# A change to a kernel

A Trainium2 kernel in raw Bass. Each change is traced through the code before it is run; then its result is given, and at the end why.

## The inputs

From the reference program:

~~~python
kernel_name = 'mk_conv_preact_d2_conv_nchw8_71512b'
_drawn_inputs = setup_inputs
def setup_inputs(seed: int = 0):
    np.random.seed(seed)
    _w = jnp.asarray
    def _rec_inputs():
        import jax
        import jax.numpy as jnp
        _gk = jax.random.key(seed)
        x = -9.629e-05 + 1 * jax.random.normal(jax.random.fold_in(_gk, 1), (8, 8, 1024, 1024), jnp.float32)
        return x
    x = _rec_inputs()
    def _L0_conv_setup():
        import jax, jax.numpy as jnp
        import numpy as np
        import math
        B, C_IN, C_OUT = (32, 8, 8)
        H, W = (1024, 1024)
        KH, KW = (3, 3)
        STRIDE = 1
        PAD = 1
        key = jax.random.key(seed)
        k1, k2, k3 = jax.random.split(key, 3)
        stdv = math.sqrt(1.0 / (C_IN * KH * KW))
        x = jax.random.normal(k1, (B, C_IN, H, W), dtype=jnp.float32)
        weight = jax.random.uniform(k2, (C_OUT, C_IN, KH, KW), dtype=jnp.float32, minval=-stdv, maxval=stdv)
        bias = jax.random.uniform(k3, (C_OUT,), dtype=jnp.float32, minval=-stdv, maxval=stdv)
        return {'input': x, 'weight': weight, 'bias': bias}
    _L0_conv_all = _L0_conv_setup()
    _L0_conv_in = {k: v for k, v in _L0_conv_all.items() if k in ('weight', 'bias', )}
    del _L0_conv_all
    def _L1_conv_setup():
        import jax, jax.numpy as jnp
        import numpy as np
        key = jax.random.key(seed)
        k1, k2, k3 = jax.random.split(key, 3)
        x = jax.random.normal(k1, (16, 8, 1024, 1024), dtype=jnp.float32)
        weight = jax.random.normal(k2, (8, 8, 3, 3), dtype=jnp.float32) * 0.1
        bias = jax.random.normal(k3, (8,), dtype=jnp.float32) * 0.1
        return {'x': x, 'weight': weight, 'bias': bias}
    _L1_conv_all = _L1_conv_setup()
    _L1_conv_in = {k: v for k, v in _L1_conv_all.items() if k in ('weight', 'bias', )}
    del _L1_conv_all
    return {
        "x": x,
        "L0_conv_weight": _L0_conv_in["weight"],
        "L0_conv_bias": _L0_conv_in["bias"],
        "L1_conv_weight": _L1_conv_in["weight"],
        "L1_conv_bias": _L1_conv_in["bias"],
    }
def setup_inputs(seed=0):
    import zlib
    import numpy as np
    out = dict(_drawn_inputs(seed))
    spreads = {}
    factors = {}
    for name, (base, spread) in spreads.items():
        noise = np.random.default_rng([zlib.crc32(name.encode()), seed]).standard_normal(out[name].shape)
        drawn = base * np.exp(spread * noise) if base else spread * noise
        out[name] = jnp.asarray(drawn.astype(out[name].dtype))
    for name, factor in factors.items():
        out[name] = (out[name] * factor).astype(out[name].dtype)
    return out
~~~

## The kernel

This version passes the check below.

~~~python
from contextlib import ExitStack
import concourse.bass as bass
from concourse import mybir
F32 = mybir.dt.float32
ALU = mybir.AluOpType
ACT = mybir.ActivationFunctionType
AX_X = mybir.AxisListType.X
P = 128
CH = 8
IMAGES = 8
SIDE = 1024
GROUPS = 4
GROUP_CH = CH // GROUPS
GROUP_SIZE = GROUP_CH * SIDE * SIDE
EPS = 1e-5
BANK = 512
KW = 3
ROWS = P // CH
HALF = P // 2
TILE = P // 4
BLOCKS = SIDE // ROWS
UNITS = BLOCKS // 2
TRIP = 4
TRIPS = UNITS // TRIP
SLOTS = 2 * TRIP
LAST_SLOT = SLOTS - 1
PASSES = 2 * IMAGES
MAIN, ABOVE = range(2)
QUARTERS = P // TILE
HALVES = SIDE // BANK
RING = 4
KEPT = 8
KEPT_FROM = UNITS - KEPT
KEPT_ROWS = range(2 * KEPT_FROM - 1, BLOCKS - 1)
TURNS = (2 * UNITS - KEPT) // RING
assert KEPT % RING == 0
EVICTS = 3
FREE = 6
OF_MID, OF_BIAS = GROUPS, GROUPS + 1
STAT_ROWS = 256
STATS = CH * SIDE // STAT_ROWS
STAT_SLOTS = 4
STAT_PARTS = STAT_ROWS * SIDE // P // BANK
PER_GROUP = STATS * STAT_PARTS // GROUPS
PARTS = UNITS * 2 * HALVES
LATE = 2
LATE_PARTS = LATE * 2 * HALVES
SPLIT_AT = (0, PARTS - LATE_PARTS, PARTS)
SHARES = (1 - LATE / UNITS, LATE / UNITS)
STAT_UNITS = (list(range(0, 24, 2)) + [24, 25, 26, 27, 28, 30] + 4 * [UNITS] +
              [36, 38, 41, 43, 46, 48, 51, 53, 55, 57])
STAT_AHEAD = 2
assert len(STAT_UNITS) == STATS
MEETS = (((0, 0, 2, 0), (1, 1, 3, 0), (2, 2, 3, 0), (3, 3, 3, 0)), ((2, 0, 0, 2), (3, 0, 1, 1)))
BANDS = 2 * QUARTERS * sum(len(m) for m in MEETS)
def stat_at(g):
    return [i for i in range(STATS) if STAT_UNITS[i] == g]
def conv_preact_blocks(nc: bass.Bass, x: bass.AP, taps: bass.AP, bias_in: bass.AP,
                       group_sums: bass.AP, out: bass.AP):
    mid = nc.dram_tensor("mid_dram", (IMAGES, SIDE * CH, SIDE), F32).ap()
    x_rows = x.rearrange("n c h w -> (n c h) w")
    x_by_row = x.rearrange("n c h w -> h n c w")
    out_by_row = out.rearrange("n c h w -> h n c w")
    with ExitStack() as ctx:
        def sb(name, shape, dt=F32):
            return ctx.enter_context(nc.sbuf_tensor(name, shape, dt))
        def sem(name):
            return ctx.enter_context(nc.semaphore(name))
        x_tile = sb("x_tile", [P, SLOTS, SIDE + 2])
        out_tile = sb("out_tile", [P, RING, 2, SIDE])
        keep = sb("keep", [P, KEPT, 2, SIDE])
        stat_tile = sb("stat_tile", [P, STAT_SLOTS, STAT_PARTS * BANK])
        head = sb("head", [P, SIDE])
        pad_row = sb("pad_row", [P, SIDE])
        zeros = sb("zeros", [P, SIDE])
        one = sb("one", [P, TILE])
        ones = sb("ones", [P, SLOTS, 2])
        band = sb("band", [P, 2, 2, KW, TILE])
        ident = sb("ident", [P, 2, KW, TILE])
        is_first = sb("is_first", [P, 1])
        is_above = sb("is_above", [P, 1])
        of_layer = sb("of_layer", [P, 2])
        same_group = sb("same_group", [P, P])
        sum_parts = sb("sum_parts", [P, 2, P])
        taps_in = sb("taps_in", [P, KW * KW * CH])
        tap_sum = sb("tap_sum", [P, CH])
        sum_taps = sb("sum_taps", [P, P])
        bias_col = sb("bias_col", [P, 2])
        wts = sb("wts", [P, 2, KW, TILE])
        bias = sb("bias", [P, 1])
        bn_x = sb("bn_x", [P, STATS * STAT_PARTS, 6])
        bn_mid = sb("bn_mid", [P, PARTS, 6])
        average = sb("average", [P, P])
        own_group = sb("own_group", [P, GROUPS])
        mv_x = sb("mv_x", [P, GROUPS, 2])
        mv_mid = sb("mv_mid", [P, 2, 2])
        mean_x = sb("mean_x", [P, GROUPS])
        shift = sb("shift", [P, GROUPS])
        share_x = sb("share_x", [P, GROUPS])
        share_mid = sb("share_mid", [P, 2])
        var = sb("var", [P, GROUPS])
        root = sb("root", [P, GROUPS])
        rstd = sb("rstd", [P, GROUPS])
        newton = sb("newton", [P, GROUPS])
        picked = sb("picked", [P, 2, GROUPS])
        own_mean = sb("own_mean", [P, 1])
        own_rstd = sb("own_rstd", [P, 1])
        taken = sb("taken", [P, 1])
        above = sb("above", [P, 1])
        conv = ctx.enter_context(nc.psum_tensor("conv", [P, 2, 2, SIDE], F32))
        setup_loaded = sem("setup_loaded")
        SETUP = 16 * (BANDS + 4)
        bands_zeroed = sem("bands_zeroed")
        constants = sem("constants")
        CONSTANTS = 1 + 2 * QUARTERS + 2 + 2 + 2 + 1 + 2 * ROWS
        tap_sums = sem("tap_sums")
        rows_loaded = [sem(f"rows_loaded{s}") for s in range(SLOTS)]
        head_loaded, last_pad_loaded = sem("head_loaded"), sem("last_pad_loaded")
        last_row_loaded = sem("last_row_loaded")
        stored = [sem(f"stored{s}") for s in range(RING)]
        stat_loaded = [sem(f"stat_loaded{s}") for s in range(STAT_SLOTS)]
        stat_used = sem("stat_used")
        unit_begun, results_seen = sem("unit_begun"), sem("results_seen")
        sums_begun = sem("sums_begun")
        rows_wanted, rows_asked = sem("rows_wanted"), sem("rows_asked")
        half_added = [sem(f"half_added{i}") for i in range(2)]
        conv_done = sem("conv_done")
        second_taken = sem("second_taken")
        evicted, mid_taken = sem("evicted"), sem("mid_taken")
        mean_share, mean_summed = sem("mean_share"), sem("mean_summed")
        var_share, var_summed, var_read = sem("var_share"), sem("var_summed"), sem("var_read")
        root_done = sem("root_done")
        mean_known, above_known, pad_row_filled = sem("mean_known"), sem("above_known"), sem("pad_row_filled")
        taken_known, bias_summed = sem("taken_known"), sem("bias_summed")
        pads_written, wts_ready = sem("pads_written"), sem("wts_ready")
        chain = sem("chain")
        def units_through(n, g):
            return 2 * UNITS * n + (g + 1)
        def blocks_through(n, g):
            return 16 * (2 * TRIPS * n + (g // TRIP + 1))
        def stores_before(n, g):
            turn = g // RING if g < UNITS else (g - KEPT) // RING
            return 32 * (TURNS * n + (min(turn, KEPT_FROM // RING) if g < UNITS else turn))
        def is_kept(g):
            return KEPT_FROM <= g < UNITS
        def evicts_through(n, g, parts):
            return EVICTS * 2 * UNITS * n + (EVICTS * g + parts + FREE)
        block = ctx.enter_context(nc.Block())
        @block.sync
        def _(sp):
            def load_stat(n, i, used):
                s = i % STAT_SLOTS
                if used is not None:
                    sp.wait_ge(stat_used, used)
                    sp.sem_inc(rows_wanted)
                sp.dma_start(stat_tile[:, s],
                             x_rows[bass.ds((n * STATS + i) * STAT_ROWS, STAT_ROWS), :]
                             .rearrange("(p a) w -> p (a w)", p=P)).then_inc(stat_loaded[s], 16)
            def image(n):
                for i in range(STATS):
                    sp.wait_ge(conv_done, units_through(n, STAT_UNITS[i] - 1) if STAT_UNITS[i] else
                               2 * UNITS * n + 1)
                    sp.sem_inc(rows_wanted)
                    load_stat(n + 1, i, STATS * n + (STATS + i + 1 - STAT_SLOTS))
            for i in range(STAT_SLOTS):
                load_stat(0, i, None)
            for i in range(STAT_SLOTS, STATS):
                load_stat(0, i, i + 1 - STAT_SLOTS)
            with sp.Fori(0, IMAGES - 1) as n:
                image(n)
            for s in range(RING):
                sp.wait_ge(stored[s], stores_before(IMAGES - 1, 2 * UNITS + s))
        @block.gpsimd
        def _(pool):
            pool.memset(ident[:, :, :, :], 0.0)
            pool.memset(of_layer[:, :], 0.0)
            pool.memset(sum_taps[:, :], 0.0)
            pool.memset(average[:, :], 1.0 / P)
            pool.memset(is_first[:, :], 0.0)
            pool.memset(is_above[:, :], 0.0)
            pool.memset(one[:, :], 1.0).then_inc(constants, 1)
            made = [1]
            def alone(instruction):
                made[0] += 1
                instruction.then_inc(constants, 1)
                pool.wait_ge(constants, made[0])
            pool.wait_ge(constants, 1)
            for q in range(QUARTERS):
                part = slice(TILE * q, TILE * (q + 1))
                for kind, moved in ((MAIN, CH), (ABOVE, -3 * CH)):
                    alone(pool.affine_select(ident[part, kind, 1], one[part, :], [[-1, TILE]],
                                             ALU.is_equal, 0.0, moved, 1))
            part = slice(P - TILE, P)
            alone(pool.affine_select(is_first[part, :], one[part, 0:1], [[0, 1]],
                                     ALU.is_ge, 0.0, -3 * CH, 1))
            alone(pool.affine_select(is_above[part, :], one[part, 0:1], [[0, 1]],
                                     ALU.is_ge, 0.0, 3 * CH - 1, -1))
            for layer in range(2):
                part = slice(TILE * layer, TILE * (layer + 1))
                alone(pool.affine_select(of_layer[part, layer:layer + 1], one[part, 0:1], [[0, 1]],
                                         ALU.is_ge, 0.0, CH - 1, -1))
            pool.wait_ge(setup_loaded, SETUP)
            alone(pool.tensor_scalar(own_group[:, :], same_group[:, 0:CH:GROUP_CH],
                                     float(ROWS * GROUP_CH), 0.0, ALU.mult, ALU.add))
            for late in range(2):
                alone(pool.tensor_scalar(sum_parts[:, late], same_group[:, :], SHARES[late], 0.0,
                                         ALU.mult, ALU.add))
            pool.wait_ge(tap_sums, 2)
            for layer in range(2):
                part = slice(TILE * layer, TILE * layer + CH)
                for r in range(ROWS):
                    alone(pool.tensor_scalar(sum_taps[part, CH * r:CH * (r + 1)], tap_sum[part, :],
                                             -1.0, 0.0, ALU.mult, ALU.add))
            def store(n, g, i):
                layer, u = divmod(g, UNITS)
                row = ROWS * (2 * u + i)
                if layer == 0:
                    to = mid[bass.ds(n, 1), CH * row:CH * (row + ROWS), :].rearrange("n a w -> (n a) w")
                else:
                    to = out_by_row[row:row + ROWS, bass.ds(n, 1)].rearrange("r n c w -> r (n c) w")
                pool.wait_ge(evicted, evicts_through(n, g, EVICTS if i else 1))
                pool.sem_inc(results_seen)
                pool.dma_start(to, out_tile[:, g % RING, i]).then_inc(stored[g % RING], 16)
            with pool.Fori(0, IMAGES) as n:
                for g in range(2 * UNITS):
                    if g % UNITS == 0:
                        pool.wait_ge(wts_ready, 2 * n + (g // UNITS + 1))
                        pool.sem_inc(results_seen)
                        pool.tensor_scalar(pad_row[0:CH, :], zeros[0:CH, :], own_mean[0:CH, 0:1],
                                           None, ALU.add).then_inc(pad_row_filled, 1)
                    if not is_kept(g):
                        for i in range(2):
                            store(n, g, i)
        @block.scalar
        def _(act):
            act.dma_start(bias_col[:, :], bias_in).then_inc(setup_loaded, 16)
            act.dma_start(same_group[:, :], group_sums[:, 0, :]).then_inc(setup_loaded, 16)
            for layer in range(2):
                act.dma_start(taps_in[TILE * layer:TILE * layer + CH, :],
                              taps[layer].rearrange("c k t -> c (k t)")).then_inc(setup_loaded, 16)
            act.sem_inc(evicted, FREE)
            act.wait_ge(bands_zeroed, 1)
            def load_taps(layer, kind, start, met):
                r, lo, hi, tap = met
                act.dma_start(band[start + CH * r:start + CH * (r + 1), layer, kind, :,
                                   CH * lo:CH * (hi + 1)],
                              taps[layer, :, :, CH * tap:CH * (tap + hi - lo + 1)]) \
                   .then_inc(setup_loaded, 16)
            for layer in range(2):
                for q in range(QUARTERS):
                    for kind in (MAIN, ABOVE):
                        for met in MEETS[kind]:
                            load_taps(layer, kind, TILE * q, met)
            def rows_of(layer, n, first, rows):
                if layer == 0:
                    return x_by_row[first:first + rows, bass.ds(n, 1)].rearrange("r n c w -> r (n c) w")
                return mid[bass.ds(n, 1), CH * first:CH * (first + rows), :] \
                    .rearrange("n a w -> (n a) w")
            def load_block(layer, n, b):
                first = ROWS * b + 1
                rows = ROWS - 1 if b == BLOCKS - 1 else ROWS
                act.dma_start(x_tile[0:CH * rows, b % SLOTS, 1:SIDE + 1],
                             rows_of(layer, n, first, rows)).then_inc(rows_loaded[b % SLOTS], 16)
            def load_head(layer, n):
                act.dma_start(head[P - CH:P, :], rows_of(layer, n, 0, 1)).then_inc(head_loaded, 16)
            def load_last_pad(layer, n):
                act.wait_ge(pad_row_filled, 2 * n + (layer + 1))
                act.sem_inc(rows_asked)
                act.dma_start(x_tile[P - CH:P, LAST_SLOT, 1:SIDE + 1], pad_row[0:CH, :]) \
                    .then_inc(last_pad_loaded, 16)
            def load_kept(n, b):
                if b < 2 * KEPT_FROM:
                    rows = rows_of(1, n, ROWS * b + 1, ROWS - 1)
                else:
                    rows = keep[CH:P, b // 2 - KEPT_FROM, b % 2]
                act.dma_start(x_tile[0:P - CH, b % SLOTS, 1:SIDE + 1], rows) \
                   .then_inc(rows_loaded[b % SLOTS], 16)
            def load_last_row(b):
                act.dma_start(x_tile[P - CH:P, b % SLOTS, 1:SIDE + 1],
                              keep[0:CH, (b + 1) // 2 - KEPT_FROM, (b + 1) % 2]) \
                   .then_inc(last_row_loaded, 16)
            def kept_rows_at(g):
                blocks = (2 * (g + TRIP - 1 - UNITS) + 1, 2 * (g + TRIP - UNITS))
                return [b for b in blocks if b in KEPT_ROWS]
            def load_next(n, g, last_image):
                layer, u = divmod(g, UNITS)
                if g == UNITS:
                    for s in range(RING):
                        act.wait_ge(stored[s], stores_before(n, UNITS + s))
                        act.sem_inc(rows_asked)
                if g == UNITS - TRIP:
                    for s in range(RING):
                        act.wait_ge(stored[s], stores_before(n, UNITS - TRIP - RING + s))
                        act.sem_inc(rows_asked)
                if layer == 1 and u == 0 and not last_image:
                    load_head(0, n + 1)
                for b in kept_rows_at(g - 1):
                    if b == kept_rows_at(g - 1)[0]:
                        through = kept_rows_at(g - 1)[-1] - KEPT_ROWS[0] + 1
                        act.wait_ge(last_row_loaded, 16 * len(KEPT_ROWS) * n + 16 * through)
                        act.sem_inc(rows_asked)
                    load_kept(n, b)
                if layer == 0 and u == RING:
                    act.wait_ge(stored[0], stores_before(n, RING))
                    act.sem_inc(rows_asked)
                    load_head(1, n)
                def load(to, of):
                    at = g + to
                    if at // UNITS == 1 and 2 * (at % UNITS) + of in KEPT_ROWS:
                        load_last_row(2 * (at % UNITS) + of)
                    elif at // UNITS == 1 and 2 * (at % UNITS) + of == BLOCKS - 1:
                        load_kept(n, BLOCKS - 1)
                    elif at // UNITS < 2:
                        load_block(at // UNITS, n, 2 * (at % UNITS) + of)
                    elif not last_image:
                        load_block(0, n + 1, 2 * (at % UNITS) + of)
                if (g + TRIP - 1) % UNITS == UNITS - 1:
                    load_last_pad(layer, n)
                    load(TRIP, 0)
                    act.wait_ge(last_pad_loaded, 32 * n + 16 * (layer + 1))
                    act.sem_inc(rows_asked)
                    load(TRIP - 1, 1)
                else:
                    load(TRIP - 1, 1)
                    load(TRIP, 0)
            def evict(n, g, first_image, last_image):
                layer, u = divmod(g, UNITS)
                parity = g % 2
                to = keep[:, g - KEPT_FROM] if is_kept(g) else out_tile[:, g % RING]
                slot = g % RING
                act.wait_ge(conv_done, units_through(n, g))
                if (g >= RING or not first_image) and not is_kept(g):
                    act.wait_ge(stored[slot], stores_before(n, g))
                if layer == 0 and RING <= u < KEPT_FROM:
                    act.wait_ge(mid_taken, UNITS * n + (u - RING + 1))
                if layer == 1 and u < RING:
                    act.wait_ge(mid_taken, UNITS * n + (KEPT_FROM + u - RING + 1))
                act.activation(to[:, 0], conv[:, parity, 0], ACT.Identity,
                               bias=bias[:, 0:1]).then_inc(evicted, 1)
                if layer == 0 and u >= UNITS - LATE:
                    act.wait_ge(second_taken, LATE * n + (u - (UNITS - LATE) + 1))
                act.activation(to[HALF:P, 1], conv[0:HALF, parity, 1], ACT.Identity,
                               bias=bias[0:HALF, 0:1]).then_inc(evicted, 1)
                act.activation(to[0:HALF, 1], conv[HALF:P, parity, 1], ACT.Identity,
                               bias=bias[HALF:P, 0:1]).then_inc(evicted, 1)
                load_next(n, g, last_image)
            def begin(n, layer):
                p = 2 * n + layer
                act.wait_ge(mean_known, p + 1)
                act.activation(x_tile[:, :, 0:SIDE + 2:SIDE + 1], ones[:, :, :], ACT.Identity,
                               scale=own_mean[:, 0:1])
                act.wait_ge(var_read, p + 1)
                columns = 1 if layer else GROUPS
                act.activation(root[:, 0:columns], var[:, 0:columns], ACT.Sqrt).then_inc(root_done, 1)
                part = slice(P - TILE, P)
                act.wait_ge(above_known, p + 1)
                act.sem_inc(rows_asked)
                act.wait_ge(head_loaded, 16 * (p + 1))
                act.activation(x_tile[part, LAST_SLOT, 1:SIDE + 1], head[part, :], ACT.Identity,
                               bias=above[part, 0:1], scale=is_first[part, 0:1]) \
                   .then_inc(pads_written, 1)
                act.wait_ge(wts_ready, p + 1)
            def image(n, first_image=False, last_image=False):
                for layer in range(2):
                    begin(n, layer)
                    for u in range(UNITS):
                        evict(n, layer * UNITS + u, first_image, last_image)
            load_head(0, 0)
            for b in range(LAST_SLOT):
                load_block(0, 0, b)
            image(0, first_image=True)
            with act.Fori(1, IMAGES - 1) as n:
                image(n)
            image(IMAGES - 1, last_image=True)
        @block.tensor
        def _(pe):
            def sums(p):
                pe.wait_ge(evicted, EVICTS * UNITS * p + (FREE - EVICTS))
                pe.wait_ge(mean_share, p + 1)
                pe.sem_inc(unit_begun)
                nc.tensor.matmul(conv[:, 0, 0, 0:GROUPS], average[:, :], mv_x[:, :, 0], start=True,
                                 stop=True)
                for late in range(2):
                    last = nc.tensor.matmul(conv[:, 0, 0, OF_MID:OF_MID + 1], sum_parts[:, late],
                                            mv_mid[:, late, 0:1], start=(late == 0),
                                            stop=(late == 1))
                last.then_inc(mean_summed, 1)
                pe.wait_ge(var_share, p + 1)
                pe.sem_inc(unit_begun)
                nc.tensor.matmul(conv[:, 0, 0, 0:GROUPS], average[:, :], share_x[:, :], start=True,
                                 stop=True)
                for late in range(2):
                    last = nc.tensor.matmul(conv[:, 0, 0, OF_MID:OF_MID + 1], sum_parts[:, late],
                                            share_mid[:, late:late + 1], start=(late == 0),
                                            stop=(late == 1))
                last.then_inc(var_summed, 1)
                pe.wait_ge(taken_known, p + 1)
                pe.sem_inc(unit_begun)
                nc.tensor.matmul(conv[:, 0, 0, OF_BIAS:OF_BIAS + 1], sum_taps[:, :], taken[:, :], start=True,
                                 stop=True).then_inc(bias_summed, 1)
            def rows_of(first, rows, slot, c, kw):
                at = c * BANK + kw
                return x_tile[first:first + rows, slot, at:at + BANK]
            def columns_of(parity, i, quarter, c):
                column = TILE * ((quarter + 2 * i) % 4)
                return conv[column:column + TILE, parity, i, c * BANK:(c + 1) * BANK]
            def add(parity, j, i, c, kw):
                first, end = c == 0 and kw == 0, c == 1 and kw == KW - 1
                slot = 2 * j + i
                for q in range(QUARTERS):
                    part = slice(TILE * q, TILE * (q + 1))
                    nc.tensor.matmul(columns_of(parity, i, q, c), wts[part, MAIN, kw],
                                     rows_of(TILE * q, TILE, slot, c, kw), start=first, stop=end)
                for q in range(QUARTERS):
                    above = (q - 1) % QUARTERS
                    part = slice(TILE * above, TILE * (above + 1))
                    last = nc.tensor.matmul(columns_of(parity, i, q, 1 - c), wts[part, ABOVE, kw],
                                            rows_of(TILE * above, TILE,
                                                    slot if q else (slot - 1) % SLOTS, 1 - c, kw),
                                            start=first, stop=end)
                return last
            def convolve(p, t, j):
                parity = j % 2
                for i in range(2):
                    pe.wait_ge(rows_loaded[2 * j + i], 16 * (TRIPS * p + t) + 16)
                pe.wait_ge(evicted, EVICTS * (UNITS * p + TRIP * t) + (EVICTS * (j - 1) + FREE))
                pe.sem_inc(unit_begun)
                for kw in range(KW):
                    for i in range(2):
                        last = add(parity, j, i, 0, kw)
                        if kw == KW - 1:
                            last.then_inc(half_added[i], 1)
                for kw in range(KW):
                    for i in range(2):
                        if kw == 0:
                            pe.wait_ge(half_added[i], UNITS * p + TRIP * t + (j + 1))
                            pe.sem_inc(unit_begun)
                        last = add(parity, j, i, 1, kw)
                last.then_inc(conv_done, 1)
            pe.wait_ge(setup_loaded, SETUP)
            pe.wait_ge(constants, CONSTANTS)
            with pe.Fori(0, PASSES) as p:
                sums(p)
                pe.wait_ge(pads_written, p + 1)
                pe.wait_ge(wts_ready, p + 1)
                pe.sem_inc(unit_begun)
                with pe.Fori(0, TRIPS) as t:
                    for j in range(TRIP):
                        convolve(p, t, j)
        @block.vector
        def _(dve):
            AT_START, FOR_IMAGE = 1, 21
            begun, steps = [0], [0]
            def after_all(instruction):
                steps[0] += 1
                return instruction.then_inc(chain, 1)
            def wait_for_all():
                dve.wait_ge(chain, begun[0] + steps[0])
            def take_x(n, i, turn):
                s = i % STAT_SLOTS
                dve.wait_ge(stat_loaded[s], 16 * (n * (STATS // STAT_SLOTS) + turn))
                for q in range(STAT_PARTS):
                    last = dve.bn_stats(bn_x[:, i * STAT_PARTS + q, :],
                                        stat_tile[:, s, q * BANK:(q + 1) * BANK])
                last.then_inc(stat_used, 1)
            def take_mid(n, u):
                of = keep[:, u - KEPT_FROM] if is_kept(u) else out_tile[:, u % RING]
                for i in range(2):
                    dve.wait_ge(evicted, evicts_through(n, u, EVICTS if i else 1))
                    for h in range(HALVES):
                        last = dve.bn_stats(bn_mid[:, (2 * u + i) * HALVES + h, :],
                                            of[:, i, h * BANK:(h + 1) * BANK])
                last.then_inc(mid_taken, 1)
            def take_mid_late(n, u):
                dve.wait_ge(conv_done, units_through(n, u))
                for i in (1, 0):
                    if i == 0:
                        last.then_inc(second_taken, 1)
                        dve.wait_ge(evicted, evicts_through(n, u, 1))
                    for h in range(HALVES):
                        last = dve.bn_stats(bn_mid[:, (2 * u + i) * HALVES + h, :],
                                            conv[:, u % 2, i, h * BANK:(h + 1) * BANK])
                last.then_inc(mid_taken, 1)
            def aggregate_mid(late):
                return dve.bn_aggr(mv_mid[:, late, :], bn_mid[:, SPLIT_AT[late]:SPLIT_AT[late + 1], :]
                                   .rearrange("p a b -> p (a b)"))
            def aggregate_x():
                for g in range(GROUPS):
                    last = dve.bn_aggr(mv_x[:, g, :], bn_x[:, g * PER_GROUP:(g + 1) * PER_GROUP, :]
                                       .rearrange("p a b -> p (a b)"))
                return last
            def var_shares_x():
                after_all(dve.tensor_copy(mean_x[:, :], conv[:, 0, 0, 0:GROUPS]))
                wait_for_all()
                after_all(dve.tensor_tensor(shift[:, :], mv_x[:, :, 0], mean_x[:, :], ALU.subtract))
                wait_for_all()
                after_all(dve.tensor_tensor(shift[:, :], shift[:, :], shift[:, :], ALU.mult))
                wait_for_all()
                dve.tensor_tensor(share_x[:, :], shift[:, :], mv_x[:, :, 1], ALU.add) \
                   .then_inc(var_share, 1)
                after_all(dve.tensor_tensor(picked[:, 0], own_group[:, :], mean_x[:, :], ALU.mult))
                wait_for_all()
                after_all(dve.tensor_reduce(own_mean[:, :], picked[:, 0], AX_X, ALU.add))
                wait_for_all()
                dve.sem_inc(mean_known)
            def var_shares_mid():
                after_all(dve.tensor_copy(own_mean[:, :], conv[:, 0, 0, OF_MID:OF_MID + 1]))
                wait_for_all()
                dve.sem_inc(mean_known)
                after_all(dve.tensor_scalar(shift[:, 0:2], mv_mid[:, :, 0], own_mean[:, 0:1], None,
                                            ALU.subtract))
                wait_for_all()
                after_all(dve.tensor_tensor(shift[:, 0:2], shift[:, 0:2], shift[:, 0:2], ALU.mult))
                wait_for_all()
                dve.tensor_tensor(share_mid[:, :], shift[:, 0:2], mv_mid[:, :, 1], ALU.add) \
                   .then_inc(var_share, 1)
            def sums_of(n, layer):
                p = 2 * n + layer
                dve.wait_ge(mean_summed, p + 1)
                if layer:
                    var_shares_mid()
                else:
                    var_shares_x()
                dve.tensor_tensor(above[:, :], own_mean[:, :], is_above[:, :], ALU.mult) \
                   .then_inc(above_known, 1)
                first = OF_MID if layer else 0
                columns = 1 if layer else GROUPS
                dve.wait_ge(var_summed, p + 1)
                dve.tensor_scalar(var[:, 0:columns], conv[:, 0, 0, first:first + columns], EPS, None,
                                  ALU.add).then_inc(var_read, 1)
                dve.wait_ge(root_done, p + 1)
                after_all(dve.reciprocal(rstd[:, :], root[:, :]))
                wait_for_all()
                after_all(dve.tensor_tensor(newton[:, :], rstd[:, :], rstd[:, :], ALU.mult))
                wait_for_all()
                after_all(dve.tensor_tensor(newton[:, :], newton[:, :], var[:, :], ALU.mult))
                wait_for_all()
                after_all(dve.tensor_scalar(newton[:, :], newton[:, :], -0.5, 1.5, ALU.mult, ALU.add))
                wait_for_all()
                if layer:
                    after_all(dve.tensor_tensor(own_rstd[:, :], rstd[:, 0:1], newton[:, 0:1], ALU.mult))
                else:
                    after_all(dve.tensor_tensor(rstd[:, :], rstd[:, :], newton[:, :], ALU.mult))
                    wait_for_all()
                    after_all(dve.tensor_tensor(picked[:, 1], own_group[:, :], rstd[:, :], ALU.mult))
                    wait_for_all()
                    after_all(dve.tensor_reduce(own_rstd[:, :], picked[:, 1], AX_X, ALU.add))
                wait_for_all()
                dve.scalar_tensor_tensor(taken[:, :], own_mean[:, :], own_rstd[:, 0:1],
                                         of_layer[:, layer:layer + 1], ALU.mult, ALU.mult) \
                   .then_inc(taken_known, 1)
                dve.scalar_tensor_tensor(wts[:, :, :, :], band[:, layer], own_rstd[:, 0:1],
                                         ident[:, :, :, :], ALU.mult, ALU.add)
                dve.wait_ge(bias_summed, p + 1)
                dve.tensor_scalar(bias[:, :], conv[:, 0, 0, OF_BIAS:OF_BIAS + 1],
                                  bias_col[:, layer:layer + 1], None, ALU.add).then_inc(wts_ready, 1)
            def image(n, last_image):
                begun[0] = FOR_IMAGE * n + AT_START
                steps[0] = 0
                sums_of(n, 0)
                for g in range(2 * UNITS):
                    if g < UNITS - LATE:
                        take_mid(n, g)
                    elif g < UNITS:
                        if g == UNITS - LATE:
                            dve.wait_ge(mid_taken, UNITS * n + (UNITS - LATE))
                            dve.sem_inc(sums_begun)
                            aggregate_mid(0)
                        take_mid_late(n, g)
                    if g == UNITS - 1:
                        dve.wait_ge(mid_taken, UNITS * n + UNITS)
                        dve.sem_inc(sums_begun)
                        after_all(aggregate_mid(1))
                        wait_for_all()
                        dve.tensor_tensor(mv_mid[:, 1, 0:1], mv_mid[:, 1, 0:1], bias[:, :], ALU.add) \
                           .then_inc(mean_share, 1)
                        sums_of(n, 1)
                    if not last_image:
                        for i in stat_at(g - STAT_AHEAD):
                            take_x(n + 1, i, i // STAT_SLOTS + 1)
                            if i == STATS - 1:
                                dve.wait_ge(stat_used, STATS * n + 2 * STATS)
                                dve.sem_inc(sums_begun)
                                aggregate_x().then_inc(mean_share, 1)
                assert steps[0] == FOR_IMAGE, steps
            dve.memset(head[:, :], 0.0)
            dve.memset(mv_mid[:, :, :], 0.0)
            dve.memset(share_mid[:, :], 0.0)
            dve.memset(root[:, :], 1.0)
            dve.memset(var[:, :], 1.0)
            after_all(dve.memset(band[:, :, :, :, :], 0.0))
            wait_for_all()
            dve.engine_nop().then_inc(bands_zeroed, 1)
            dve.memset(zeros[:, :], 0.0)
            dve.memset(ones[:, :, :], 1.0)
            with dve.Fori(0, STATS // STAT_SLOTS - 1) as k:
                for s in range(STAT_SLOTS):
                    dve.wait_ge(stat_loaded[s], 16 * (k + 1))
                    for q in range(STAT_PARTS):
                        last = dve.bn_stats(
                            bn_x[:, bass.ds(k * (STAT_SLOTS * STAT_PARTS) + (s * STAT_PARTS + q), 1), :]
                            .rearrange("p a b -> p (a b)"),
                            stat_tile[:, s, q * BANK:(q + 1) * BANK])
                    last.then_inc(stat_used, 1)
            dve.wait_ge(setup_loaded, SETUP)
            for layer in range(2):
                part = slice(TILE * layer, TILE * layer + CH)
                dve.tensor_reduce(tap_sum[part, :],
                                  taps_in[part, :].rearrange("p (k c) -> p c k", c=CH), AX_X, ALU.add) \
                   .then_inc(tap_sums, 1)
            for i in range(STATS - STAT_SLOTS, STATS):
                take_x(0, i, STATS // STAT_SLOTS)
            dve.wait_ge(stat_used, STATS)
            dve.sem_inc(sums_begun)
            aggregate_x().then_inc(mean_share, 1)
            dve.wait_ge(constants, CONSTANTS)
            with dve.Fori(0, IMAGES - 1) as n:
                image(n, False)
            image(IMAGES - 1, True)
def _taps(weight, np):
    return np.transpose(np.asarray(weight)[:, :, ::-1, :], (1, 3, 2, 0)).reshape(CH, KW, -1)
def _group_sums(np):
    channel, row = np.arange(P) % CH, np.arange(P) // CH
    same = (channel[:, None] // GROUP_CH) == (channel[None, :] // GROUP_CH)
    inner = (row >= 1) & (row <= ROWS - 2)
    parts = (same / (ROWS * GROUP_CH), same * inner[:, None] / GROUP_SIZE,
             same * (row == 0)[:, None] / GROUP_SIZE,
             same * (row == ROWS - 1)[:, None] / GROUP_SIZE)
    return np.ascontiguousarray(np.stack(parts, axis=1), dtype=np.float32)
def kernel(x, L0_conv_weight, L0_conv_bias, L1_conv_weight, L1_conv_bias):
    import numpy as np
    import concourse.bacc as bacc
    from concourse.bass_utils import run_bass_kernel_spmd
    biases = np.stack([np.asarray(L0_conv_bias), np.asarray(L1_conv_bias)], axis=1)
    arrays = {
        "x_dram": np.ascontiguousarray(x),
        "taps_dram": np.ascontiguousarray(np.stack([_taps(L0_conv_weight, np),
                                                    _taps(L1_conv_weight, np)])),
        "bias_dram": np.ascontiguousarray(np.tile(biases, (ROWS, 1))),
        "group_sums_dram": _group_sums(np),
    }
    nc = bacc.Bacc("TRN2", target_bir_lowering=False, num_devices=1)
    args = [nc.dram_tensor(name, a.shape, mybir.dt.from_np(a.dtype), kind="ExternalInput").ap()
            for name, a in arrays.items()]
    out = nc.dram_tensor("out_dram", (IMAGES, CH, SIDE, SIDE), F32, kind="ExternalOutput").ap()
    conv_preact_blocks(nc, *args, out)
    result = run_bass_kernel_spmd(nc, [arrays], core_ids=[0])
    return result.results[0]["out_dram"]
~~~

## The check

Each version is built for the chip and then run in the instruction-level simulator with its race detector on. The run must end, and the outputs must be finite and agree with the reference within bounds. A version can fail by a data race, a semaphore race, a deadlock, NaN or inf, wrong values, a read of memory that it has not written, or a refusal by the build. The simulator fills memory that was never written with NaN and refuses most reads of bytes that still belong to an earlier tile. The race detector takes semaphore waits and drains, with what follows from them, as order. Queue order serves between TensorE's matmuls and transposes, except in the row-tile case below; on another engine it does not order a compute instruction's write after an earlier compute instruction's read, whatever the distance. It also counts as data races, when nothing orders them, two engines on one PSUM bank and 32-partition quadrant, reads included; two matmuls from different row tiles of one tiling mode into one bank and quadrant; and two Pool instructions in which different Q7 cores both read or both write the same 16 partitions, the cores being counted from each operand's start partition. A wait on an engine's compute instruction covers its earlier compute instructions. Most reads of SBUF or PSUM bytes last written under another tensor's name are refused, padding included.

## Change 1, to the kernel above

~~~diff
--- before.py
+++ after.py
@@ -47,8 +47,8 @@
 LATE_PARTS = LATE * 2 * HALVES
 SPLIT_AT = (0, PARTS - LATE_PARTS, PARTS)
 SHARES = (1 - LATE / UNITS, LATE / UNITS)
-STAT_UNITS = (list(range(0, 24, 2)) + [24, 25, 26, 27, 28, 30] + 4 * [UNITS] +
-              [36, 38, 41, 43, 46, 48, 51, 53, 55, 57])
+STAT_UNITS = (list(range(1, 24, 2)) + [25, 27, 29] + 4 * [UNITS] +
+              [35, 37, 38, 40, 42, 44, 45, 47, 49, 51, 53, 55, 57])
 STAT_AHEAD = 2
 assert len(STAT_UNITS) == STATS
 MEETS = (((0, 0, 2, 0), (1, 1, 3, 0), (2, 2, 3, 0), (3, 3, 3, 0)), ((2, 0, 0, 2), (3, 0, 1, 1)))
@@ -122,7 +122,7 @@
         stat_used = sem("stat_used")
         unit_begun, results_seen = sem("unit_begun"), sem("results_seen")
         sums_begun = sem("sums_begun")
-        rows_wanted, rows_asked = sem("rows_wanted"), sem("rows_asked")
+        rows_wanted, stats_asked = sem("rows_wanted"), sem("stats_asked")
         half_added = [sem(f"half_added{i}") for i in range(2)]
         conv_done = sem("conv_done")
         second_taken = sem("second_taken")
@@ -156,18 +156,94 @@
                 sp.dma_start(stat_tile[:, s],
                              x_rows[bass.ds((n * STATS + i) * STAT_ROWS, STAT_ROWS), :]
                              .rearrange("(p a) w -> p (a w)", p=P)).then_inc(stat_loaded[s], 16)
-            def image(n):
-                for i in range(STATS):
-                    sp.wait_ge(conv_done, units_through(n, STAT_UNITS[i] - 1) if STAT_UNITS[i] else
-                               2 * UNITS * n + 1)
+            def rows_of(layer, n, first, rows):
+                if layer == 0:
+                    return x_by_row[first:first + rows, bass.ds(n, 1)].rearrange("r n c w -> r (n c) w")
+                return mid[bass.ds(n, 1), CH * first:CH * (first + rows), :] \
+                    .rearrange("n a w -> (n a) w")
+            def load_block(layer, n, b):
+                first = ROWS * b + 1
+                rows = ROWS - 1 if b == BLOCKS - 1 else ROWS
+                sp.dma_start(x_tile[0:CH * rows, b % SLOTS, 1:SIDE + 1],
+                             rows_of(layer, n, first, rows)).then_inc(rows_loaded[b % SLOTS], 16)
+            def load_head(layer, n):
+                sp.dma_start(head[P - CH:P, :], rows_of(layer, n, 0, 1)).then_inc(head_loaded, 16)
+            def load_last_pad(layer, n):
+                sp.wait_ge(pad_row_filled, 2 * n + (layer + 1))
+                sp.sem_inc(rows_wanted)
+                sp.dma_start(x_tile[P - CH:P, LAST_SLOT, 1:SIDE + 1], pad_row[0:CH, :]) \
+                    .then_inc(last_pad_loaded, 16)
+            def load_kept(n, b):
+                if b < 2 * KEPT_FROM:
+                    rows = rows_of(1, n, ROWS * b + 1, ROWS - 1)
+                else:
+                    rows = keep[CH:P, b // 2 - KEPT_FROM, b % 2]
+                sp.dma_start(x_tile[0:P - CH, b % SLOTS, 1:SIDE + 1], rows) \
+                  .then_inc(rows_loaded[b % SLOTS], 16)
+            def load_last_row(b):
+                sp.dma_start(x_tile[P - CH:P, b % SLOTS, 1:SIDE + 1],
+                             keep[0:CH, (b + 1) // 2 - KEPT_FROM, (b + 1) % 2]) \
+                  .then_inc(last_row_loaded, 16)
+            def kept_rows_at(g):
+                blocks = (2 * (g + TRIP - 1 - UNITS) + 1, 2 * (g + TRIP - UNITS))
+                return [b for b in blocks if b in KEPT_ROWS]
+            def load_next(n, g, last_image):
+                layer, u = divmod(g, UNITS)
+                if g == UNITS:
+                    for s in range(RING):
+                        sp.wait_ge(stored[s], stores_before(n, UNITS + s))
+                        sp.sem_inc(rows_wanted)
+                if g == UNITS - TRIP:
+                    for s in range(RING):
+                        sp.wait_ge(stored[s], stores_before(n, UNITS - TRIP - RING + s))
+                        sp.sem_inc(rows_wanted)
+                if layer == 1 and u == 0 and not last_image:
+                    load_head(0, n + 1)
+                if layer == 0 and u == RING:
+                    sp.wait_ge(stored[0], stores_before(n, RING))
                     sp.sem_inc(rows_wanted)
-                    load_stat(n + 1, i, STATS * n + (STATS + i + 1 - STAT_SLOTS))
+                    load_head(1, n)
+                def load(to, of):
+                    at = g + to
+                    if at // UNITS == 1 and 2 * (at % UNITS) + of in KEPT_ROWS:
+                        load_last_row(2 * (at % UNITS) + of)
+                    elif at // UNITS == 1 and 2 * (at % UNITS) + of == BLOCKS - 1:
+                        load_kept(n, BLOCKS - 1)
+                    elif at // UNITS < 2:
+                        load_block(at // UNITS, n, 2 * (at % UNITS) + of)
+                    elif not last_image:
+                        load_block(0, n + 1, 2 * (at % UNITS) + of)
+                if (g + TRIP - 1) % UNITS == UNITS - 1:
+                    load_last_pad(layer, n)
+                    load(TRIP, 0)
+                    sp.wait_ge(last_pad_loaded, 32 * n + 16 * (layer + 1))
+                    sp.sem_inc(rows_wanted)
+                    load(TRIP - 1, 1)
+                else:
+                    load(TRIP - 1, 1)
+                    load(TRIP, 0)
+                if kept_rows_at(g):
+                    through = kept_rows_at(g)[-1] - KEPT_ROWS[0] + 1
+                    sp.wait_ge(last_row_loaded, 16 * len(KEPT_ROWS) * n + 16 * through)
+                    sp.sem_inc(rows_wanted)
+                    for b in kept_rows_at(g):
+                        load_kept(n, b)
+            def image(n, last_image):
+                for g in range(2 * UNITS):
+                    sp.wait_ge(conv_done, units_through(n, g))
+                    sp.sem_inc(rows_wanted)
+                    load_next(n, g, last_image)
             for i in range(STAT_SLOTS):
                 load_stat(0, i, None)
             for i in range(STAT_SLOTS, STATS):
                 load_stat(0, i, i + 1 - STAT_SLOTS)
+                if i == STATS - STAT_SLOTS:
+                    load_head(0, 0)
+                    for b in range(LAST_SLOT):
+                        load_block(0, 0, b)
             with sp.Fori(0, IMAGES - 1) as n:
-                image(n)
+                image(n, False)
+            image(IMAGES - 1, True)
             for s in range(RING):
                 sp.wait_ge(stored[s], stores_before(IMAGES - 1, 2 * UNITS + s))
         @block.gpsimd
@@ -251,78 +327,13 @@
                     for kind in (MAIN, ABOVE):
                         for met in MEETS[kind]:
                             load_taps(layer, kind, TILE * q, met)
-            def rows_of(layer, n, first, rows):
-                if layer == 0:
-                    return x_by_row[first:first + rows, bass.ds(n, 1)].rearrange("r n c w -> r (n c) w")
-                return mid[bass.ds(n, 1), CH * first:CH * (first + rows), :] \
-                    .rearrange("n a w -> (n a) w")
-            def load_block(layer, n, b):
-                first = ROWS * b + 1
-                rows = ROWS - 1 if b == BLOCKS - 1 else ROWS
-                act.dma_start(x_tile[0:CH * rows, b % SLOTS, 1:SIDE + 1],
-                             rows_of(layer, n, first, rows)).then_inc(rows_loaded[b % SLOTS], 16)
-            def load_head(layer, n):
-                act.dma_start(head[P - CH:P, :], rows_of(layer, n, 0, 1)).then_inc(head_loaded, 16)
-            def load_last_pad(layer, n):
-                act.wait_ge(pad_row_filled, 2 * n + (layer + 1))
-                act.sem_inc(rows_asked)
-                act.dma_start(x_tile[P - CH:P, LAST_SLOT, 1:SIDE + 1], pad_row[0:CH, :]) \
-                    .then_inc(last_pad_loaded, 16)
-            def load_kept(n, b):
-                if b < 2 * KEPT_FROM:
-                    rows = rows_of(1, n, ROWS * b + 1, ROWS - 1)
-                else:
-                    rows = keep[CH:P, b // 2 - KEPT_FROM, b % 2]
-                act.dma_start(x_tile[0:P - CH, b % SLOTS, 1:SIDE + 1], rows) \
-                   .then_inc(rows_loaded[b % SLOTS], 16)
-            def load_last_row(b):
-                act.dma_start(x_tile[P - CH:P, b % SLOTS, 1:SIDE + 1],
-                              keep[0:CH, (b + 1) // 2 - KEPT_FROM, (b + 1) % 2]) \
-                   .then_inc(last_row_loaded, 16)
-            def kept_rows_at(g):
-                blocks = (2 * (g + TRIP - 1 - UNITS) + 1, 2 * (g + TRIP - UNITS))
-                return [b for b in blocks if b in KEPT_ROWS]
-            def load_next(n, g, last_image):
-                layer, u = divmod(g, UNITS)
-                if g == UNITS:
-                    for s in range(RING):
-                        act.wait_ge(stored[s], stores_before(n, UNITS + s))
-                        act.sem_inc(rows_asked)
-                if g == UNITS - TRIP:
-                    for s in range(RING):
-                        act.wait_ge(stored[s], stores_before(n, UNITS - TRIP - RING + s))
-                        act.sem_inc(rows_asked)
-                if layer == 1 and u == 0 and not last_image:
-                    load_head(0, n + 1)
-                for b in kept_rows_at(g - 1):
-                    if b == kept_rows_at(g - 1)[0]:
-                        through = kept_rows_at(g - 1)[-1] - KEPT_ROWS[0] + 1
-                        act.wait_ge(last_row_loaded, 16 * len(KEPT_ROWS) * n + 16 * through)
-                        act.sem_inc(rows_asked)
-                    load_kept(n, b)
-                if layer == 0 and u == RING:
-                    act.wait_ge(stored[0], stores_before(n, RING))
-                    act.sem_inc(rows_asked)
-                    load_head(1, n)
-                def load(to, of):
-                    at = g + to
-                    if at // UNITS == 1 and 2 * (at % UNITS) + of in KEPT_ROWS:
-                        load_last_row(2 * (at % UNITS) + of)
-                    elif at // UNITS == 1 and 2 * (at % UNITS) + of == BLOCKS - 1:
-                        load_kept(n, BLOCKS - 1)
-                    elif at // UNITS < 2:
-                        load_block(at // UNITS, n, 2 * (at % UNITS) + of)
-                    elif not last_image:
-                        load_block(0, n + 1, 2 * (at % UNITS) + of)
-                if (g + TRIP - 1) % UNITS == UNITS - 1:
-                    load_last_pad(layer, n)
-                    load(TRIP, 0)
-                    act.wait_ge(last_pad_loaded, 32 * n + 16 * (layer + 1))
-                    act.sem_inc(rows_asked)
-                    load(TRIP - 1, 1)
-                else:
-                    load(TRIP - 1, 1)
-                    load(TRIP, 0)
+            def load_stat(n, i):
+                s = i % STAT_SLOTS
+                act.wait_ge(stat_used, STATS * n + (i + 1 - STAT_SLOTS))
+                act.sem_inc(stats_asked)
+                act.dma_start(stat_tile[:, s],
+                              x_rows[bass.ds((n * STATS + i) * STAT_ROWS, STAT_ROWS), :]
+                              .rearrange("(p a) w -> p (a w)", p=P)).then_inc(stat_loaded[s], 16)
             def evict(n, g, first_image, last_image):
                 layer, u = divmod(g, UNITS)
                 parity = g % 2
@@ -343,7 +354,9 @@
                                bias=bias[0:HALF, 0:1]).then_inc(evicted, 1)
                 act.activation(to[0:HALF, 1], conv[HALF:P, parity, 1], ACT.Identity,
                                bias=bias[HALF:P, 0:1]).then_inc(evicted, 1)
-                load_next(n, g, last_image)
+                if not last_image:
+                    for i in stat_at(g + 1):
+                        load_stat(n + 1, i)
             def begin(n, layer):
                 p = 2 * n + layer
                 act.wait_ge(mean_known, p + 1)
@@ -354,7 +367,7 @@
                 act.activation(root[:, 0:columns], var[:, 0:columns], ACT.Sqrt).then_inc(root_done, 1)
                 part = slice(P - TILE, P)
                 act.wait_ge(above_known, p + 1)
-                act.sem_inc(rows_asked)
+                act.sem_inc(stats_asked)
                 act.wait_ge(head_loaded, 16 * (p + 1))
                 act.activation(x_tile[part, LAST_SLOT, 1:SIDE + 1], head[part, :], ACT.Identity,
                                bias=above[part, 0:1], scale=is_first[part, 0:1]) \
@@ -365,9 +378,6 @@
                     begin(n, layer)
                     for u in range(UNITS):
                         evict(n, layer * UNITS + u, first_image, last_image)
-            load_head(0, 0)
-            for b in range(LAST_SLOT):
-                load_block(0, 0, b)
             image(0, first_image=True)
             with act.Fori(1, IMAGES - 1) as n:
                 image(n)
~~~

### Trace

1. The diff, hunk by hunk.
 - `STAT_UNITS` gets new entries; `STAT_AHEAD` stays 2.
 - The semaphore `rows_asked` becomes `stats_asked`.
 - The SP block gains `load_block`, `load_head`, `load_last_pad`, `load_kept`, `load_last_row` and `load_next` (`x_tile`, `head`, `pad_row`, `keep`, `mid`; `rows_loaded`, `head_loaded`, `last_pad_loaded`, `last_row_loaded`). It loses the per-image statistics loads. The load of the kept blocks moves from the start of the next `g` to the end of the same `g`.
 - The SP prologue issues `load_head(0, 0)` and seven blocks after statistics load 28, and a peeled `image(IMAGES - 1, True)` is added.
 - The ACT block loses the row loads and gains `load_stat(n, i)` (`stat_tile`, `stat_used`, `stat_loaded`), called at the end of `evict`.
 - `begin` increments `stats_asked`, and ACT's prologue loads go.

2. Constants: `BLOCKS` = 1024/16 = 64, `UNITS` = 32, `KEPT_FROM` = 24, `STATS` = 8192/256 = 32, `KEPT_ROWS` = 47..62. The new list has 12 (1,3,...,23) + 3 (25,27,29) + 4 (32,32,32,32) + 13 (35..57) = 32 entries, so the assert holds. Indices: i=0..11 are 1..23, i=12,13,14 are 25,27,29, i=15..18 are 32, i=19 is 35, i=31 is 57.

3. Prologue. Is `head` written by the DMA before `dve.memset(head[:, :], 0.0)` is done? ACT used to sit behind `bands_zeroed`; SP does not. At i=28 SP has waited `stat_used` >= 28+1-4 = 25. Those increments come from DVE `bn_stats` issued after the memset, and a wait on an engine's compute instruction covers its earlier compute instructions. Closed by `sp.wait_ge(stat_used, used)`. The seven `x_tile` blocks have no earlier access, since ACT writes only columns 0 and 1025 plus slot 7 in `begin`. SP does not stall either: DVE's `Fori` consumes loads 0..27 without needing rows.

4. Slot reuse under SP. At `g` SP waits `conv_done` >= 64n+g+1. `load(3, 1)` writes slot 2((g-1)%4)+1, whose last reader is unit g through the ABOVE matmuls; `load(4, 0)` writes slot 2(g%4), read last by unit g. At g=0: slots 7 and 0; at g=13: slots 1 and 2; at g=63: slots 5 and 6. Both are free once `conv_done` holds.
 Slot 7's first-row pad is written by ACT in `begin`. PE waits `pads_written` before unit 0, so block 7's load behind `conv_done` follows it. In the other direction, the last-pad DMA precedes block 63's DMA through `sp.wait_ge(last_pad_loaded, ...)`. PE then waits `rows_loaded[7]`, and ACT waits `conv_done` of that unit before the next `begin`. Ordered.

5. `head`: `load_head(1, n)` at g=4 and `load_head(0, n+1)` at g=32 follow `conv_done`, which follows `pads_written` and so ACT's read. `mid` row 0 is covered by `stored[0]` >= `stores_before(n, 4)`.

6. `keep` is now read by DMAs on SP while ACT writes it. Is the read ordered? The first `load_last_row`, b=47, comes at g=52, when `conv_done` of unit 52 is in. PE's wait on `evicted` for that unit covers evictions through unit 50, including units 24..31. The Trainium skill (DMA page) says the full completion count is what shows that data has landed. `last_row_loaded` is waited to the exact number issued (`through` = 1 at g=52, 16 at g=60) before the companion `load_kept`. The next image's write to `keep` follows `rows_loaded`, PE and `conv_done`. Closed.

7. Statistics loads on ACT. For image n+1 the wait is `stat_used` >= 32(n+1)+i-3, so item i-4 must have been taken. DVE takes item k in its iteration g = U(k)+2, after `take_mid` of that g. ACT issues item i after evicting U(i)-1. ACT is now the waiter, and ACT also feeds DVE through `evicted`. Can the two wait on each other?
 - i=0, n=0: `stat_used` >= 29. DVE has already taken all 32 items before its image loop. Fine.
 - i=4 (U=9): needs item 0, taken at DVE g=3; ACT has evicted through 8. Fine.
 - i=15 (ACT g=31): needs item 11 (U=23), taken at g=25. Fine.
 - i=16: item 12 (U=25), at g=27. i=17: item 13 (U=27), at g=29. Fine.
 - i=18: item 14 (U=29), taken at g=31. This one falls on the layer boundary.

8. Follow i=18 with n=0. After its last activation of unit 31, ACT runs `for i in stat_at(g + 1)`, which is `stat_at(32)` = 15,16,17,18. For 18 it waits `stat_used` >= 32+18-3 = 47. Before item 14 is taken, the count is 32 + 14 (items 0..13) = 46.
 DVE at g=31 runs `take_mid_late`, then `if g == UNITS - 1:` with `sums_of(n, 1)`, and only afterwards `for i in stat_at(g - STAT_AHEAD)`, which is `stat_at(29)` = item 14.
 Inside `sums_of(n, 1)`: `mean_summed` comes from PE, `var_share` and `var_summed` follow, and then `dve.wait_ge(root_done, p + 1)`, i.e. `root_done` >= 2.
 That increment belongs to `act.activation(root[...], ..., ACT.Sqrt).then_inc(root_done, 1)` in `begin(0, 1)`. ACT reaches it only after `evict(0, 31, ...)` returns, hence after the wait for 47.

9. Could 47 be reached otherwise? `stat_used` is incremented only in DVE's prologue loop and `take_x`, in DVE program order, once per item. Item 14 is the 47th. `root_done` has one producer, ACT. So ACT waits on DVE, DVE on ACT. PE stops at `taken_known` of pass 1 and Pool at `wts_ready`. SP stops at `conv_done` of unit 32. The cycle does not depend on timing.
 In the earlier list, four loads at unit 32 were also present, but they were issued by SP, whose stall did not hold up `begin`.

10. Remaining places. i=19 (U=35) needs item 15 (U=32), taken at g=34; ACT has evicted through 34, so it would be served. i=20 (37) needs item 16, also at 34. i=23 (42) needs item 19 (35), at g=37; i=26 (45) needs item 22 (40), at g=42, with evictions through 44. All fine. Only the boundary item fails.

11. Is anything met earlier, in units 0..31 of image 0? SP's waits on `stored` at g=4 and g=28 name counts already fixed by then: `stored[0]` >= 32, and >= 192 for units 20..23. Units 24..31 are kept and store nothing, and the next store into slot 0 is behind ACT's own wait. `load_last_pad` at g=28 waits `pad_row_filled` >= 1, which Pool gives at g=0. `stat_loaded[s]` has one DMA in flight per slot, since the slot's earlier item must be taken first. No race or bad value is found before the stall.

12. Weighing: the row-load move to SP is ordered throughout. The statistics wait on ACT at g=31 for `stat_used` 47 closes a cycle with `root_done` in the first image on every schedule. The forecast is a deadlock.

Verdict before the run: it deadlocks (chance of passing: 3 in 100).

### Result

The version deadlocked.

~~~text
DeadlockException: Deadlock detected!
simulate(): machine quiescent with 6 timeline(s) still parked — deadlock:
  Core 0: DVE waits for ACT, ACT waits for DVE.
  The program has branches, so an instruction said to be still to come may never run.
  Core 0: DVE is stuck at I-5558 (Reciprocal, kernel.py:542): root_done (Sem140) is 1 and must be >= 2. ACT I-2813 (Activation, kernel.py:367) would add 1, but comes 3 instructions after I-2808, where ACT is stuck; 4 more instructions would add to it.
  Core 0: ACT is stuck at I-2808 (EventSemaphore, just before kernel.py:334): stat_used (Sem123) is 46 and must be >= 47. DVE I-5161 (BNStats, kernel.py:473) adds 1 on each pass of its loop, and DVE is stuck in that loop at I-5558; 31 more instructions would add to it.
  Core 0: PE is stuck at I-4374 (EventSemaphore, just before kernel.py:409): taken_known (Sem144) is 1 and must be >= 2. DVE I-5103 (TensorScalarPtr, kernel.py:559) adds 1 on each pass of its loop, and DVE is stuck in that loop at I-5558; 3 more instructions would add to it.
  Core 0: PL is stuck at I-1970 (EventSemaphore, just before kernel.py:305): wts_ready (Sem147) is 1 and must be >= 2. DVE I-5106 (TensorScalarPtr, kernel.py:565) adds 1 on each pass of its loop, and DVE is stuck in that loop at I-5558; 3 more instructions would add to it.
  Core 0: SP is stuck at I-644 (EventSemaphore, just after kernel.py:167): conv_done (Sem131) is 32 and must be >= 33. PE I-4507 (Matmult, kernel.py:427) adds 1 on each pass of its loop, and PE is stuck in that loop at I-4374; 3 more instructions would add to it.
~~~

## Trying a fix

Step 8 found this fault. ACT holds `stat_used` at 46 against 47, wanting item 14. DVE holds `root_done` at 1 against 2, which ACT would add in `begin`. Item 14 has to be taken before `sums_of(n, 1)`, so its entry 29 must be at most 28.

~~~diff
--- before.py
+++ after.py
@@ -48,5 +48,5 @@
 SPLIT_AT = (0, PARTS - LATE_PARTS, PARTS)
 SHARES = (1 - LATE / UNITS, LATE / UNITS)
-STAT_UNITS = (list(range(1, 24, 2)) + [25, 27, 29] + 4 * [UNITS] +
+STAT_UNITS = (list(range(1, 24, 2)) + [25, 27, 28] + 4 * [UNITS] +
               [35, 37, 38, 40, 42, 44, 45, 47, 49, 51, 53, 55, 57])
 STAT_AHEAD = 2
~~~

With entry 28, ACT loads item 14 after evicting unit 27, when item 10 is long due at g=23. DVE takes item 14 at g=30, ahead of `sums_of(n, 1)`, so `stat_used` reaches 47 without `begin`. The list keeps 32 entries and the other waits have earlier items. No buffer or semaphore is added. The remaining risk is a race in the row loads moved to SP, which the stall hid; recounting their waits finds none. Chance of passing: 88 in 100.

The patched version passed the check.

The run confirms that the deadlock is gone and that no race appears in the row loads moved to SP; the patched version was not run on a chip. The patch cures the cycle without added order. It gives up only one unit of spacing: item 14 is loaded and taken one unit earlier, and the rest of change 1 stands. The printed list shows no other place to mend.

## Why change 1 failed

A wait must not stand before its own engine's increment that the awaited engine needs first. Item i on ACT needs item i - 4, and DVE takes an item `STAT_AHEAD` units after its `STAT_UNITS` entry. The four entries at `UNITS` are all issued at g = 31, so items 11 to 14 must be taken by g = 30. In the passing kernel SP issued these loads, so a wait there did not keep ACT from `begin`. By the code's semaphore arithmetic a chip would hang too (not run).

The trace in hindsight. The forecast was right. Step 8 decided it, and step 9 showed that no other instruction could give the 47th increment.

Step 6 is false in "`through` = 1 at g=52, 16 at g=60". At g = 52 `kept_rows_at` gives 47 and 48, so `through` is 2. It reaches 16 at g = 59, and g = 60 has no kept row. The number waited still matches the number issued.

Step 10 is false in "i=26 (45)" and "with evictions through 44". Item 26 has unit 47 and item 25 has unit 45. Item 26 needs item 22 (40), taken at g = 42, with evictions through 46. Neither slip changes the cause, and the patched version passed with the row loads on SP.

To carry over. When waiting loads move onto an engine that also feeds their consumer, check at each phase boundary that the last awaited count is reached before the consumer needs that engine's next-phase result.
